# A change to a kernel

A Trainium2 kernel in raw Bass. Each change is traced through the code before it is run; then its result is given, and at the end why.

## The inputs

The reference program's inputs, by name, type and shape:

~~~text
x: float32 [4, 256, 256]
fside_BxSxS_0: float32 [4, 256, 256]
cond_512: float32 [4, 64]
L0_cond_w: float32 [256]
L0_cond_u: float32 [256]
L0_ffn_Wr: float32 [256, 8]
L0_ffn_We: float32 [8, 256, 256]
L0_ffn_be: float32 [8, 256]
L1_cond_w: float32 [256]
L1_cond_u: float32 [256]
L1_ffn_Wr: float32 [8, 256]
L1_ffn_Wg: float32 [8, 176, 256]
L1_ffn_Wu: float32 [8, 176, 256]
L1_ffn_Wd: float32 [8, 256, 176]
L2_cond_w: float32 [256]
L2_cond_u: float32 [256]
L2_ffn_gate_w: float32 [256, 8]
L2_ffn_w1: float32 [8, 256, 128]
L2_ffn_b1: float32 [8, 128]
L2_ffn_w2: float32 [8, 128, 256]
L2_ffn_b2: float32 [8, 256]
L2_ffn_shared_w1: float32 [256, 256]
L2_ffn_shared_b1: float32 [256]
L2_ffn_shared_w2: float32 [256, 256]
L2_ffn_shared_b2: float32 [256]
L3_cond_w: float32 [256]
L3_cond_u: float32 [256]
L3_ffn_gate_w: float32 [60, 256]
L3_ffn_shared_gate_w: float32 [1, 256]
L3_ffn_w13: float32 [60, 352, 256]
L3_ffn_w2: float32 [60, 256, 176]
L3_ffn_se_gate_up_w: float32 [1408, 256]
L3_ffn_se_down_w: float32 [256, 704]
~~~

## The kernel

This version passes the check below. Parts that the changes do not touch are left out, as marked.

~~~python
from contextlib import ExitStack
import numpy as np
import concourse.bass as bass
from concourse import mybir
# ... lines 5 to 10 stand in the diff
ACT = mybir.ActivationFunctionType
AX = mybir.AxisListType
B, T, C = 4, 256, 256
N = B * T
KC = C // P
TT = N // P
HALF = 512
LAYERS = 4
SEGS = KC * B
E = 8
# ... lines 21 to 25 left out
E3, K3 = 60, 4
ISH = 704
# ... lines 28 to 35 stand in the diff
            return ctx.enter_context(nc.sbuf_tensor(name, shape, dt))
        def sem(name):
            return ctx.enter_context(nc.semaphore(name))
        xT = sb("xT", [P, KC, N])
        kv = sb("kv", [P, KC, N])
# ... lines 41 to 47 stand in the diff
        yT = sb("yT", [P, KC, N])
        ident = sb("ident", [P, P])
        identb = sb("identb", [P, P], BF16)
        tri = sb("tri", [P, 3, P], BF16)
        sel = sb("sel", [P, E + CH1 + CH2 + 1, P], BF16)
        iota = sb("iota", [P, P])
        pcol = sb("pcol", [P, 1])
        scanmask1 = sb("scanmask1", [P, E * 2 * TT])
        scanmask3 = sb("scanmask3", [P, E3 * TT])
        tbl8 = sb("tbl8", [P, TT])
        wu = sb("wu", [P, 2, LAYERS, KC])
        cond = sb("cond", [P, B, 64])
        tf = sb("tf", [P, B])
        tfhalf = sb("tfhalf", [P, B])
        tfout = sb("tfout", [P, B])
        tfout8 = sb("tfout8", [P, SEGS])
# ... lines 64 to 75 stand in the diff
        biasp = sb("biasp", [P, 2, 3, C], BF16)
        biasr = sb("biasr", [P, 2, C])
# ... lines 78 to 83 left out
        gates = sb("gates", [P, TT, E + 1])
        g3 = sb("g3", [P, TT, P], BF16)
        gT = sb("gT", [P, N], BF16)
        lg = sb("lg", [P, TT, E3 + 1])
        mx = sb("mx", [P, TT, 8])
# ... lines 89 to 100 stand in the diff
        tincl = sb("tincl", [P, E3])
        tbase = sb("tbase", [P, E3])
        ones60 = sb("ones60", [P, E3])
# ... lines 104 to 119 stand in the diff
        hT3 = sb("hT3", [IH, 2, 2 * P])
        o3 = sb("o3", [P, RING, C])
# ... lines 122 to 124 left out
        w13 = [tile[:, 0:KC * 2 * I1] for tile in weights3]
        w2 = [tile[0:IH, KC * 2 * I1:KC * 2 * I1 + 2 * C] for tile in weights3]
# ... lines 127 to 135 stand in the diff
        ps_w = ctx.enter_context(nc.psum_tensor("ps_w", [P, HALF], F32))
        ps_m = ctx.enter_context(nc.psum_tensor("ps_m", [P, HALF], F32))
        ps_wb = ps_w[:, :].bitcast(BF16)
        in_cond, in_w, in_kv, in_x = sem("in_cond"), sem("in_w"), sem("in_kv"), sem("in_x")
        in_const = sem("in_const")
        tf_sum, tf_sig, tf_ready = sem("tf_sum"), sem("tf_sig"), sem("tf_ready")
# ... lines 142 to 153 stand in the diff
        class Ffn:
            def __init__(self, name, chunks):
                self.n = chunks
                self.w_in = [sem(f"{name}_w_in0"), sem(f"{name}_w_in1")]
                self.g_done = sem(f"{name}_g_done")
                self.u_done = sem(f"{name}_u_done")
                self.w_done = sem(f"{name}_w_done")
                self.g_read = sem(f"{name}_g_read")
# ... lines 162 to 168 left out
        onehots, tok_ps, tok_ready = sem("onehots"), sem("tok_ps"), sem("tok_ready")
        sgate_in, sgate_out = sem("sgate_in"), sem("sgate_out")
        w13_tile = [sem(f"w13_tile{r}") for r in range(RING)]
        w2_tile = [sem(f"w2_tile{r}") for r in range(RING)]
        x_tile = [sem(f"x_tile{r}") for r in range(RING)]
        o_tile = [sem(f"o_tile{r}") for r in range(RING)]
        tcol, xt_ps, xt_sb = sem("tcol"), sem("xt_ps"), sem("xt_sb")
        gu_ps, sg_sb, h_sb = sem("gu_ps"), sem("sg_sb"), sem("h_sb")
# ... lines 177 to 183 stand in the diff
            body(0, 0)
            body(1, 1)
            with eng.Fori(1, looped) as i:
                body(2 * i, 0)
                body(2 * i + 1, 1)
            for j in range(2 * looped, n):
# ... lines 190 to 195 stand in the diff
        @block.sync
        def _(sp):
            sp.dma_start(cond[:, :, :], t["cond"].rearrange("b d -> (b d)").partition_broadcast(P)
# ... lines 199 to 212 stand in the diff
                sp.dma_start(bias[r:r + E + 1, 1, :], t["b2"]).then_inc(bias_in, 16)
            def load_chunks(f, src, width):
                def body(j, slot):
                    if not (isinstance(j, int) and j < 2):
                        sp.wait_ge(f.h_used, 2 * j - 2)
                    sp.dma_start(wring[:, slot, 0:width],
                                 src[bass.ds(j * P, P), :]).then_inc(f.w_in[slot], 16)
# ... lines 220 to 247 left out
            with sp.Fori(0, TT) as i:
                sp.wait_ge(fin_ready, i + 1)
                sp.dma_start(t["out"][bass.ds(i * P, P), :],
                             fin[:, bass.ds(i, 1), :].rearrange("p a c -> p (a c)")).then_inc(out_done, 16)
            sp.wait_ge(out_done, 16 * TT)
        @block.tensor
        def _(pe):
# ... lines 255 to 262 stand in the diff
                last.then_inc(lg_done, 1)
            def turn_gates(l):
                pe.wait_ge(gate_split, l + 1)
                for k in range(TT):
                    last = nc.tensor.transpose(ps_wb[:, k * P:(k + 1) * P], g3[:, k, :], identb[:, :])
                last.then_inc(gT_ps, 1)
                pe.wait_ge(gT_ready, l + 1)
# ... lines 270 to 302 left out
            def gated(f, has_up, row_of, opened):
# ... lines 304 to 311 left out
                def body(j, slot):
                    for h in range(2):
# ... lines 314 to 323 left out
                        if has_up:
                            if not start:
                                pe.wait_ge(f.u_read, q)
                            for k in range(KC):
                                last = mm(ps_u[:, :], wring[:, slot, C + k * P:C + (k + 1) * P],
                                          yT[:, k, h * HALF:(h + 1) * HALF], start=(k == 0), stop=(k == KC - 1))
                            last.then_inc(f.u_done, 1)
                        spread(f, q, row_of(j), h)
                        if not start:
                            down(q - 1, j if h else j - 1, slot if h else 1 - slot, 1 - h,
                                 isinstance(q, int) and q == 2 * f.n - 1)
                n = f.n
                over_pairs(pe, n, body, last_peeled=True)
# ... lines 337 to 345 stand in the diff
            turn_gates(2)
            add_bias(1)
            gated(f2, False, lambda j: j + (E + CH1), True)
            router(3, router3, E3 + 1)
            for k in range(TT):
                for c in range(KC):
                    last = nc.tensor.transpose(ps_acc[:, k // 4, (k % 4) * C + c * P:(k % 4) * C + (c + 1) * P],
# ... lines 353 to 368 stand in the diff
            xt_bank = [ps_acc[:, 0, 0:C], ps_acc[:, 0, HALF:HALF + C]]
            gu_bank = [ps_acc[:, 1, 0:2 * I1], ps_acc[:, 1, HALF:HALF + 2 * I1]]
# ... lines 371 to 423 left out
                for r in range(RING):
                    tile_step(RING * i + r, r, i)
# ... lines 426 to 431 stand in the diff
                if k >= 2:
                    pe.wait_ge(fin_ready, k - 1)
                for c in range(KC):
                    last = nc.tensor.transpose([ps_g, ps_u][k % 2][:, c * P:(c + 1) * P],
                                               xT[:, c, k * P:(k + 1) * P], ident[:, :])
                last.then_inc(xo_ps, 1)
# ... lines 438 to 456 stand in the diff
                for n, (c, h) in enumerate(QUARTERS):
                    if l:
                        act.wait_ge(x_upd, 4 * (l - 1) + n + 1)
                    fn(quarter(yT, c, h), quarter(xT, c, h), ACT.Sigmoid).then_inc(y_sig, 1)
            def softmax_exp(n, tile):
                act.wait_ge(exp_in, n)
                fn(tile, tile, ACT.Exp).then_inc(exp_out, 1)
            def copy_gT(l):
                act.wait_ge(gT_ps, l + 1)
                nc.scalar.copy(gT[:, :], ps_wb).then_inc(gT_ready, 1)
            def activate(f, func, bias_of, skip_u):
                def body(j, slot):
                    if bias_of:
                        nc.scalar.copy(b1_col[:, slot:slot + 1], b1[:, bass.ds(j, 1)]).then_inc(b1_ready, 1)
                    for h in range(2):
# ... lines 472 to 479 left out
                        fn(act_h[:, h, :], ps_g[:, :], func, **kw).then_inc(f.g_read, 1)
                over_pairs(act, f.n, body)
# ... lines 482 to 489 stand in the diff
            softmax_exp(3, small[:, 0, :])
            copy_gT(2)
            activate(f2, ACT.Gelu, True, True)
            input_sigmoid(3)
            for k in range(4):
                act.wait_ge(yt_ps, k + 1)
                nc.scalar.copy(y_tok[:, 2 * k:2 * k + 2, :].rearrange("p k c -> p (k c)"),
# ... lines 497 to 504 stand in the diff
            def tile_step(j, r, lap):
                static = isinstance(j, int)
# ... lines 507 to 526 left out
            act.wait_ge(tok_ready, 1)
            nc.scalar.copy(xgT[:, 0, :], xt_bank[0]).then_inc(xt_sb, 1)
# ... lines 529 to 531 left out
            with act.Fori(2, n_loop) as i:
                for r in range(RING):
# ... lines 534 to 551 stand in the diff
                if not (isinstance(j, int) and j < RING):
                    pool.wait_ge(xt_ps, j - RING + 1)
                nc.gpsimd.tensor_copy(tok_col[:, r:r + 1], tok_i[:, bass.ds(j, 1)]).then_inc(tcol, 1)
                pool.wait_ge(tcol, j + 1)
                pool.nop(nofuse=True)
                nc.gpsimd.indirect_dma_start(
                    xg[:, r, :], None, t["y_rows"],
                    bass.IndirectOffsetOnAxis(ap=tok_col[:, r:r + 1], axis=0)).then_inc(x_tile[r], 16)
# ... lines 560 to 578 left out
        def _(dve):
            v = nc.vector
            n_steps = [0]
            def link(ins):
                n_steps[0] += 1
                ins.then_inc(dve_step, 1)
                dve.wait_ge(dve_step, n_steps[0])
            def go(ins):
                n_steps[0] += 1
                ins.then_inc(dve_step, 1)
            def split(hi, mid, lo, whole, rest, done):
                link(v.tensor_copy(hi, whole))
                link(v.tensor_tensor(rest, whole, hi, ALU.subtract))
# ... lines 592 to 674 stand in the diff
                split(g3[:, :, 0:n], g3[:, :, GCOLS:GCOLS + n], g3[:, :, 2 * GCOLS:2 * GCOLS + n],
                      gates[:, :, 0:n], r1[:, :, 0:n], gate_split)
            def weigh(out, k, w, n_exp):
                return v.tensor_tensor(out, oh[:, k, :, 0:n_exp], w.unsqueeze(2).broadcast_to([P, TT, n_exp]),
                                       ALU.mult)
# ... lines 680 to 688 stand in the diff
                link(v.tensor_tensor(small[:, 3, :], small[:, 0, :], small[:, 2, :], ALU.mult))
                go(weigh(r1[:, :, 0:E], 0, small[:, 2, :], E))
# ... lines 691 to 714 stand in the diff
                    dve.wait_ge(f0.w_done, q + 1)
                    if not (isinstance(q, int) and q < 2):
                        dve.wait_ge(f0.h_used, q - 1)
# ... lines 718 to 724 stand in the diff
                    for h in range(2):
                        q = 2 * j + h
                        dve.wait_ge(f.g_read, q + 1)
                        src = act_h[:, h, :]
                        if has_up:
# ... lines 730 to 732 left out
                            v.tensor_tensor(prod_h[:, h, :], act_h[:, h, :], ps_u[:, :], ALU.mult).then_inc(f.u_read, 1)
                            dve.wait_ge(f.u_read, q + 1)
                            src = prod_h[:, h, :]
                        dve.wait_ge(f.w_done, q + 1)
                        if not (isinstance(q, int) and q < 2):
# ... lines 738 to 744 stand in the diff
                    for slot in range(2):
                        body(2 * i + slot, slot, None if l_mix is None else 2 * i + (slot - 2))
                if f.n % 2:
                    body(f.n - 1, 0, None)
# ... lines 749 to 767 stand in the diff
            link(v.tensor_scalar(cum[:, 0:n1], cum[:, 0:n1], float(CAP), None, ALU.is_le))
            for k in range(2):
                link(weigh([r1, r2][k][:, :, 0:E], k, small[:, 3 + k, :], E))
                link(v.tensor_tensor([r1, r2][k][:, :, 0:E], [r1, r2][k][:, :, 0:E],
                                     cum[:, 0:n1].rearrange("p (e k) -> p k e", e=E)[:, k * TT:(k + 1) * TT, :],
# ... lines 773 to 847 stand in the diff
                static = isinstance(j, int)
                if not static or j < MAXTILES:
# ... lines 850 to 852 left out
                    v.tensor_tensor(h3[:, r % 2, :], sg3[:, r % 2, :], gu_bank[r % 2][:, I1:2 * I1],
                                    ALU.mult).then_inc(h_sb, 1)
# ... lines 855 to 888 left out
def kernel(**inputs):
# ... lines 890 to 893 left out
    def channel_major(x):
        return np.ascontiguousarray(x.reshape(-1, KC, P).transpose(2, 1, 0))
# ... lines 896 to 912 left out
    routers = np.stack([cols(a["L0_ffn_Wr"]), cols(a["L1_ffn_Wr"].T), cols(a["L2_ffn_gate_w"])], 1)
# ... lines 914 to 920 stand in the diff
        expert = np.full(P, min(row, E))
        if E <= j < E + CH1:
            expert = (P * (j - E) + q) // I1
        for part in range(3):
            sel[part * GCOLS + expert, j, q] = 1
    n1, n3 = 2 * TT, TT
# ... lines 927 to 933 stand in the diff
        "scanmask3": np.tile((np.arange(E3 * n3) % n3 > 0).astype(f32), (P, 1)),
        "tbl8": np.tile((P * np.arange(TT)).astype(f32), (P, 1)),
# ... lines 936 to 955 left out
~~~

## The check

Each version is built for the chip and then run in the instruction-level simulator with its race detector on. The run must end, and the outputs must be finite and agree with the reference within bounds. A version can fail by a data race, a semaphore race, a deadlock, NaN or inf, wrong values, a read of memory that it has not written, or a refusal by the build. The simulator fills memory that was never written with NaN and refuses most reads of bytes that still belong to an earlier tile.

## Change 1, to the kernel above

~~~diff
--- before.py
+++ after.py
@@ -5,6 +5,7 @@
 P = 128
 F32 = mybir.dt.float32
 BF16 = mybir.dt.bfloat16
+F16 = mybir.dt.float16
 I32 = mybir.dt.int32
 U32 = mybir.dt.uint32
 ALU = mybir.AluOpType
@@ -28,8 +29,10 @@
 CH3 = -(-ISH // P)
 IH = I1 // 2
 MAXTILES = E3 + (K3 * N - E3) // P
+TILE_COLS = MAXTILES + MAXTILES % 2
 RING = 6
-M_STEPS = 11
+SUMS = 6
+QUOT = 3
 def build(nc, t):
     with ExitStack() as ctx:
         def sb(name, shape, dt=F32):
@@ -41,7 +44,6 @@
         ek = sb("ek", [P, KC, N])
         ekv = sb("ekv", [P, KC, N])
         euk = sb("euk", [P, LAYERS, KC, N])
-        cnum = sb("cnum", [P, 2, KC, N])
         ekr = sb("ekr", [P, KC, N])
         ekvr = sb("ekvr", [P, KC, N])
         mix = sb("mix", [P, KC, N])
@@ -64,12 +66,13 @@
         ew = sb("ew", [P, LAYERS, KC])
         base_decay = sb("base_decay", [P, LAYERS, KC])
         decay = sb("decay", [P, LAYERS, SEGS])
-        nf = sb("nf", [P, T])
-        nb = sb("nb", [P, T])
-        num = sb("num", [P, T])
-        df = sb("df", [P, T])
-        db = sb("db", [P, T])
-        rden = sb("rden", [P, T])
+        nf = sb("nf", [P, 2, T])
+        nb = sb("nb", [P, 2, T])
+        df = sb("df", [P, 2, T])
+        db = sb("db", [P, 2, T])
+        rden = sb("rden", [P, 2, T])
+        now_d = sb("now_d", [P, T])
+        now_n = sb("now_n", [P, T])
         routers = sb("routers", [P, 3, KC, E])
         router3 = sb("router3", [P, KC, E3 + 1])
         bias = sb("bias", [P, 2, C])
@@ -89,12 +92,15 @@
         ix = sb("ix", [P, TT, 8], U32)
         ixf = sb("ixf", [P, K3, TT])
         small = sb("small", [P, 8, TT])
-        oh = sb("oh", [P, K3, TT, E3])
-        ohb = sb("ohb", [P, 2 * TT, E], BF16)
+        sum_e = sb("sum_e", [P, TT])
+        rsum_e = sb("rsum_e", [P, TT])
+        oh = sb("oh", [P, K3, TT, E3], BF16)
+        ex = sb("ex", [P, TT, E3 + K3])
+        iota16 = sb("iota16", [P, P], F16)
+        token = sb("token", [P, TT])
+        slots4 = sb("slots4", [P, K3, TT, E3])
         r1 = sb("r1", [P, TT, E3])
         r2 = sb("r2", [P, TT, E3])
-        r3 = sb("r3", [P, TT, E3])
-        mask3 = sb("mask3", [P, TT, E3], BF16)
         tot = sb("tot", [P, E3 * TT])
         cum = sb("cum", [P, E3 * TT])
         tiles3 = sb("tiles3", [P, E3])
@@ -104,16 +110,11 @@
         te_f = sb("te_f", [P, 1])
         te_i = sb("te_i", [P, 1], I32)
         te_row = sb("te_row", [1, P], I32)
-        rank_k = sb("rank_k", [P, K3, TT])
-        base_k = sb("base_k", [P, K3, TT])
-        rank_i = sb("rank_i", [P, 3, K3 * TT], I32)
-        rank_f = sb("rank_f", [P, 3, K3 * TT])
-        slot_f = sb("slot_f", [P, K3 * TT])
+        place_i = sb("place_i", [P, 2, K3 * TT], I32)
+        place_f = sb("place_f", [P, 3, K3 * TT])
         slot_i = sb("slot_i", [P, K3 * TT], I32)
-        tok_f = sb("tok_f", [P, P])
         tok_i = sb("tok_i", [P, P], I32)
         tok_col = sb("tok_col", [P, RING], I32)
-        slot_cols = sb("slot_cols", [P, 2 * K3], I32)
         xgT = sb("xgT", [P, 2, C])
         sg3 = sb("sg3", [P, 2, I1])
         h3 = sb("h3", [P, 2, I1])
@@ -127,9 +128,9 @@
         yk = euk[:, :, :, :].rearrange("p l c (k t) -> p (l c k) t", t=C)
         fin = mix[:, :, :].rearrange("p c (k t) -> p (c k) t", t=C)
         y_tok = euk[:, 2, :, :].rearrange("p c (k t) -> p (c k) t", t=C)
-        def onehot_place(tile):
-            return tile.rearrange("p c n -> p (c n)").bitcast(BF16).rearrange("p (k m) -> p k m", m=P)
-        in_tile, of_tile, of_tile_t = onehot_place(cnum[:, 0]), onehot_place(cnum[:, 1]), onehot_place(ekr[:, :, :])
+        in_tile = (ekr[:, :, :].rearrange("p c n -> p (c n)").bitcast(F16)
+                   .rearrange("p (k m) -> p k m", m=P))
+        of_tile = sb("of_tile", [P, K3 * TT, TILE_COLS], F16)
         ps_acc = ctx.enter_context(nc.psum_tensor("ps_acc", [P, KC, N], F32))
         ps_g = ctx.enter_context(nc.psum_tensor("ps_g", [P, HALF], F32))
         ps_u = ctx.enter_context(nc.psum_tensor("ps_u", [P, HALF], F32))
@@ -142,12 +143,13 @@
         dec_act, dec_ready = sem("dec_act"), sem("dec_ready")
         kmin, ek_ready, ekv_ready, ukmin, euk_ready = (sem("kmin"), sem("ek_ready"), sem("ekv_ready"),
                                                        sem("ukmin"), sem("euk_ready"))
-        c_step, m_step = sem("c_step"), sem("m_step")
+        blank = sem("blank")
+        scan_step, sum_step, m_step = sem("scan_step"), sem("sum_step"), sem("m_step")
         b1_ready = sem("b1_ready")
         x_upd, y_sig, y_ready = sem("x_upd"), sem("y_sig"), sem("y_ready")
         lg_done = sem("lg_done")
         dve_step = sem("dve_step")
-        bias_zero, bias_in, bias_split = sem("bias_zero"), sem("bias_in"), sem("bias_split")
+        bias_in, bias_split = sem("bias_in"), sem("bias_split")
         exp_in, exp_out = sem("exp_in"), sem("exp_out")
         rank_in, rank_done = sem("rank_in"), sem("rank_done")
         gate_split, gT_ps, gT_ready = sem("gate_split"), sem("gT_ps"), sem("gT_ready")
@@ -177,7 +179,7 @@
         ht_ps, ht_sb, o_ps, o_sb = sem("ht_ps"), sem("ht_sb"), sem("o_ps"), sem("o_sb")
         yk_in = [sem(f"yk_in{r}") for r in range(8)]
         x_final, xo_ps, fin_ready, out_done = sem("x_final"), sem("xo_ps"), sem("fin_ready"), sem("out_done")
-        scol, comb_step = sem("scol"), sem("comb_step")
+        comb_step = sem("comb_step")
         block = ctx.enter_context(nc.Block())
         def over_pairs(eng, n, body, last_peeled=False):
             looped = n // 2 - (1 if last_peeled and n % 2 == 0 else 0)
@@ -190,6 +192,8 @@
                 body(j, j % 2)
         def seg(tile, s):
             return tile.rearrange("p c (b t) -> p (c b) t", t=T)[:, bass.ds(s, 1), :].rearrange("p a t -> p (a t)")
+        def by_seq(rows):
+            return rows.rearrange("p (b t) -> p b t", t=T)
         QUARTERS = [(c, h) for h in range(2) for c in range(KC)]
         def quarter(tile, c, h):
             return tile[:, c, h * HALF:(h + 1) * HALF]
@@ -199,14 +203,13 @@
                          .rearrange("p (b d) -> p b d", b=B)).then_inc(in_cond, 16)
             sp.dma_start(wu[:, :, :, :], t["wu"]).then_inc(in_w, 16)
             sp.dma_start(kv[:, :, :], t["kvT"]).then_inc(in_kv, 16)
-            sp.dma_start(ekvr[:, :, :], t["kvrT"]).then_inc(in_kv, 16)
             sp.dma_start(xT[:, :, :], t["xT"]).then_inc(in_x, 16)
             consts = [(ident, "ident"), (identb, "identb"), (tri, "tri"), (sel, "sel"), (iota, "iota"),
                       (pcol, "pcol"), (scanmask1, "scanmask1"), (scanmask3, "scanmask3"), (tbl8, "tbl8"),
                       (routers, "routers"), (router3, "router3"), (b1, "b1")]
             for tile, name in consts:
                 sp.dma_start(tile[:], t[name]).then_inc(in_const, 16)
-            sp.wait_ge(bias_zero, 1)
+            sp.wait_ge(blank, 1)
             for part in range(3):
                 r = part * GCOLS
                 sp.dma_start(bias[r:r + E, 0, :], t["be"]).then_inc(bias_in, 16)
@@ -255,8 +258,9 @@
             mm = nc.tensor.matmul
             pe.wait_ge(in_const, 16 * 12)
             def router(l, w, n):
-                pe.wait_ge(y_ready, 4 * (l + 1))
                 for k in range(TT):
+                    if k % (TT // 2) == 0:
+                        pe.wait_ge(y_ready, 4 * l + (2 if k == 0 else 4))
                     for c in range(KC):
                         last = mm(ps_m[:, k * n:(k + 1) * n], yT[:, c, k * P:(k + 1) * P], w[:, c, :],
                                   start=(c == 0), stop=(c == KC - 1))
@@ -337,9 +341,11 @@
                 down(2 * n - 1, n - 1, (n - 1) % 2, 1, True)
             router(1, routers[:, 1], E)
             pe.wait_ge(rank_in, 1)
-            mm(ps_g[:, 0:2 * TT * E], tri[:, 0, :], ohb[:, :, :].rearrange("p k e -> p (k e)"), start=True, stop=True)
-            mm(ps_u[:, 0:2 * TT * E], tri[:, 2, :], ohb[:, :, :].rearrange("p k e -> p (k e)"),
-               start=True, stop=True).then_inc(rank_done, 1)
+            for ps, kind in ((ps_g, 0), (ps_u, 2)):
+                for k in range(2):
+                    last = mm(ps[:, k * TT * E:(k + 1) * TT * E], tri[:, kind, :], oh[:, k, :, 0:E],
+                              start=True, stop=True)
+            last.then_inc(rank_done, 1)
             turn_gates(1)
             gated(f1, True, lambda j: j + E, False)
             router(2, routers[:, 2], E)
@@ -353,16 +359,15 @@
                                                yT[:, c, k * P:(k + 1) * P], ident[:, :])
                 if k % 2:
                     last.then_inc(yt_ps, 1)
-            pe.wait_ge(rank_in, 2)
-            mm(ps_g[:, 0:TT * E3], tri[:, 1, :], mask3[:, :, :].rearrange("p k e -> p (k e)"), start=True, stop=True)
-            mm(ps_u[:, 0:TT * E3], tri[:, 2, :], mask3[:, :, :].rearrange("p k e -> p (k e)"),
-               start=True, stop=True).then_inc(rank_done, 1)
-            turn_gates(3)
-            pe.wait_ge(onehots, 1)
+            for k in range(K3):
+                pe.wait_ge(rank_in, 2 + k)
+                for ps, kind in ((ps_g, 1), (ps_u, 2)):
+                    last = mm(ps[:, 0:TT * E3], tri[:, kind, :], oh[:, k, :, :].rearrange("p t e -> p (t e)"),
+                              start=(k == 0), stop=(k == K3 - 1))
+            last.then_inc(rank_done, 1)
             for k in range(K3 * TT):
-                mm(ps_m[:, 0:P], in_tile[:, k, :], of_tile[:, k, :], start=(k == 0), stop=(k == K3 * TT - 1))
-            for k in range(K3 * TT):
-                last = mm(ps_m[:, P:2 * P], in_tile[:, k, :], of_tile_t[:, k, :], start=(k == 0),
+                pe.wait_ge(onehots, k + 1)
+                last = mm(ps_m[:, 0:TILE_COLS], in_tile[:, k, :], of_tile[:, k, :], start=(k == 0),
                           stop=(k == K3 * TT - 1))
             last.then_inc(tok_ps, 1)
             pe.wait_ge(tok_ready, 1)
@@ -426,6 +431,7 @@
             for j in range(RING * n_loop, MAXTILES + 2):
                 tile_step(j, j % RING, j // RING)
             pe.wait_ge(o_sb, MAXTILES)
+            turn_gates(3)
             gated(f3, True, lambda j: E + CH1 + CH2, False)
             pe.wait_ge(x_final, 4)
             for k in range(TT):
@@ -438,19 +444,22 @@
         @block.scalar
         def _(act):
             fn = nc.scalar.activation
-            act.wait_ge(in_const, 16 * 12)
+            act.wait_ge(tf_sum, 1)
+            fn(tf[:, :], tf[:, :], ACT.Sigmoid).then_inc(tf_sig, 1)
             act.wait_ge(in_w, 16)
             fn(ew[:, :, :], wu[:, 0], ACT.Exp).then_inc(dec_act, 1)
             act.wait_ge(dec_act, 1)
             fn(base_decay[:, :, :], ew[:, :, :], ACT.Exp, scale=-1.0).then_inc(dec_act, 1)
-            act.wait_ge(kmin, 2)
-            fn(ek[:, :, :], ek[:, :, :], ACT.Exp).then_inc(ek_ready, 1)
-            fn(ekr[:, :, :], ekr[:, :, :], ACT.Exp).then_inc(ek_ready, 1)
-            for l in range(LAYERS):
+            for c in range(KC):
+                act.wait_ge(kmin, c + 1)
+                fn(ek[:, c, :], ek[:, c, :], ACT.Exp).then_inc(ek_ready, 1)
+            for c in range(KC):
+                act.wait_ge(ek_ready, c + 1)
+                nc.scalar.copy(by_seq(ekr[:, c, :]), by_seq(ek[:, c, :])[:, :, ::-1]).then_inc(ek_ready, 1)
+            def exp_euk(l):
                 act.wait_ge(ukmin, l + 1)
                 fn(euk[:, l], euk[:, l], ACT.Exp).then_inc(euk_ready, 1)
-            act.wait_ge(tf_sum, 1)
-            fn(tf[:, :], tf[:, :], ACT.Sigmoid).then_inc(tf_sig, 1)
+            exp_euk(0)
             def input_sigmoid(l):
                 if l == 0:
                     act.wait_ge(in_x, 16)
@@ -482,8 +491,10 @@
             input_sigmoid(0)
             softmax_exp(1, small[:, 0, :])
             copy_gT(0)
+            for l in range(1, LAYERS):
+                exp_euk(l)
             input_sigmoid(1)
-            softmax_exp(2, lg[:, :, 0:E])
+            softmax_exp(2, ex[:, :, 0:E + 2])
             copy_gT(1)
             activate(f1, ACT.Silu, False, False)
             input_sigmoid(2)
@@ -497,8 +508,7 @@
                                ps_acc[:, k // 2, (k % 2) * HALF:(k % 2 + 1) * HALF]).then_inc(yt_sb, 1)
             act.wait_ge(sgate_in, 1)
             fn(gates[:, :, 0], small[:, 7, :], ACT.Sigmoid).then_inc(sgate_out, 1)
-            softmax_exp(4, lg[:, :, 0:E3])
-            copy_gT(3)
+            softmax_exp(4, ex[:, :, :])
             xt_bank = [ps_acc[:, 0, 0:C], ps_acc[:, 0, HALF:HALF + C]]
             gu_bank = [ps_acc[:, 1, 0:2 * I1], ps_acc[:, 1, HALF:HALF + 2 * I1]]
             o_bank = [ps_w[:, 0:C], ps_m[:, 0:C]]
@@ -534,18 +544,39 @@
                     tile_step(RING * i + r, r, i)
             for j in range(RING * n_loop, MAXTILES + 3):
                 tile_step(j, j % RING, j // RING)
+            copy_gT(3)
             activate(f3, ACT.Silu, False, False)
         @block.gpsimd
         def _(pool):
+            for tile, value in ((bias, 0.0), (g3, 0.0), (gates, 1.0), (ones60, 1.0)):
+                nc.gpsimd.memset(tile[:], value).then_inc(blank, 1)
+            def sums(l, s, par):
+                g = SEGS * l + s
+                tt = nc.gpsimd.tensor_tensor
+                if not (isinstance(g, int) and g == 0):
+                    pool.wait_ge(sum_step, SUMS * g)
+                    pool.nop(nofuse=True)
+                tt(now_d[:, :], seg(euk[:, l], s), seg(ek, s), ALU.subtract).then_inc(sum_step, 1)
+                pool.wait_ge(sum_step, SUMS * g + 1)
+                pool.nop(nofuse=True)
+                tt(now_n[:, :], now_d[:, :], seg(kv, s), ALU.mult).then_inc(sum_step, 1)
+                pool.wait_ge(scan_step, 4 * g + 2)
+                tt(nf[:, par, :], nf[:, par, :], nb[:, par, :], ALU.add).then_inc(sum_step, 1)
+                pool.wait_ge(sum_step, SUMS * g + 3)
+                tt(nf[:, par, :], nf[:, par, :], now_n[:, :], ALU.add).then_inc(sum_step, 1)
+                pool.wait_ge(scan_step, 4 * g + 4)
+                tt(df[:, par, :], df[:, par, :], db[:, par, :], ALU.add).then_inc(sum_step, 1)
+                pool.wait_ge(sum_step, SUMS * g + 5)
+                tt(df[:, par, :], df[:, par, :], now_d[:, :], ALU.add).then_inc(sum_step, 1)
+            pool.wait_ge(ek_ready, KC)
             for l in range(LAYERS):
                 pool.wait_ge(euk_ready, l + 1)
                 if l == 0:
-                    pool.wait_ge(ek_ready, 1)
-                if l >= 2:
-                    pool.wait_ge(m_step, M_STEPS * SEGS * (l - 1))
-                nc.gpsimd.tensor_tensor(euk[:, l], euk[:, l], ek[:, :, :], ALU.subtract).then_inc(c_step, 1)
-                pool.wait_ge(c_step, 2 * l + 1)
-                nc.gpsimd.tensor_tensor(cnum[:, l % 2], euk[:, l], kv[:, :, :], ALU.mult).then_inc(c_step, 1)
+                    sums(0, 0, 0)
+                    sums(0, 1, 1)
+                with pool.Fori(1 if l == 0 else 0, SEGS // 2) as i:
+                    for par in range(2):
+                        sums(l, 2 * i + par, par)
             pool.wait_ge(tok_ready, 1)
             pool.wait_ge(yt_out, 16)
             def gather(j, r):
@@ -592,83 +623,80 @@
                 link(v.tensor_copy(mid, rest))
                 link(v.tensor_tensor(rest, rest, mid, ALU.subtract))
                 v.tensor_copy(lo, rest).then_inc(done, 1)
-            dve.wait_ge(in_kv, 32)
-            v.tensor_scalar(ek[:, :, :], kv[:, :, :], 30.0, None, ALU.min).then_inc(kmin, 1)
-            v.tensor_scalar(ekr[:, :, :], ekvr[:, :, :], 30.0, None, ALU.min).then_inc(kmin, 1)
+            dve.wait_ge(in_cond, 16)
+            v.tensor_reduce(tf[:, :], cond[:, :, :], AX.X, ALU.add).then_inc(tf_sum, 1)
+            dve.wait_ge(in_kv, 16)
+            for c in range(KC):
+                v.tensor_scalar(ek[:, c, :], kv[:, c, :], 30.0, None, ALU.min).then_inc(kmin, 1)
             dve.wait_ge(in_w, 16)
-            for l in range(LAYERS):
+            def exponent(l):
                 for c in range(KC):
                     ins = v.tensor_scalar(euk[:, l, c], kv[:, c], wu[:, 1, l, c:c + 1], 30.0, ALU.add, ALU.min)
                 ins.then_inc(ukmin, 1)
-            dve.wait_ge(in_cond, 16)
-            v.tensor_reduce(tf[:, :], cond[:, :, :], AX.X, ALU.add).then_inc(tf_sum, 1)
-            go(v.memset(g3[:, :, :], 0.0))
-            go(v.memset(gates[:, :, :], 1.0))
-            go(v.memset(ones60[:, :], 1.0))
-            v.memset(bias[:, :, :], 0.0).then_inc(bias_zero, 1)
+            exponent(0)
             dve.wait_ge(tf_sig, 1)
-            link(v.tensor_scalar(tfhalf[:, :], tf[:, :], 0.5, 0.5, ALU.mult, ALU.add))
+            go(v.tensor_scalar(tfhalf[:, :], tf[:, :], 0.5, 0.5, ALU.mult, ALU.add))
             link(v.tensor_scalar(tfout[:, :], tf[:, :], 0.2, 0.8, ALU.mult, ALU.add))
             dve.wait_ge(dec_act, 2)
             for l in range(LAYERS):
                 for c in range(KC):
-                    link(v.tensor_scalar(decay[:, l, c * B:(c + 1) * B], tfhalf[:, :], base_decay[:, l, c:c + 1],
-                                         None, ALU.mult))
-            dve.wait_ge(ek_ready, 2)
-            go(v.tensor_tensor(ekv[:, :, :], ek[:, :, :], kv[:, :, :], ALU.mult))
-            link(v.tensor_tensor(ekvr[:, :, :], ekr[:, :, :], ekvr[:, :, :], ALU.mult))
-            def numerator(l, s, n):
+                    go(v.tensor_scalar(decay[:, l, c * B:(c + 1) * B], tfhalf[:, :], base_decay[:, l, c:c + 1],
+                                       None, ALU.mult))
+            for c in range(KC):
+                (go if c < KC - 1 else link)(v.tensor_copy(tfout8[:, c * B:(c + 1) * B], tfout[:, :]))
+            for c in range(KC):
+                dve.wait_ge(ek_ready, c + 1)
+                go(v.tensor_tensor(ekv[:, c, :], ek[:, c, :], kv[:, c, :], ALU.mult))
+            for c in range(KC):
+                dve.wait_ge(ek_ready, KC + c + 1)
+                (go if c < KC - 1 else link)(v.tensor_tensor(
+                    by_seq(ekvr[:, c, :]), by_seq(ekr[:, c, :]), by_seq(kv[:, c, :])[:, :, ::-1], ALU.mult))
+            def scans(l, s, par):
+                g = SEGS * l + s
+                if not (isinstance(g, int) and g < 2):
+                    dve.wait_ge(m_step, QUOT * (g - 1))
                 dec = decay[:, l, bass.ds(s, 1)].to_broadcast([P, T])
-                v.tensor_tensor_scan(nf[:, :], dec, seg(ekv, s), 0.0, ALU.mult, ALU.add).then_inc(m_step, 1)
-                v.tensor_tensor_scan(nb[:, ::-1], dec, seg(ekvr, s), 0.0, ALU.mult, ALU.add).then_inc(m_step, 1)
-                dve.wait_ge(m_step, n + 2)
-                v.tensor_tensor(nf[:, :], nf[:, :], nb[:, :], ALU.add).then_inc(m_step, 1)
-                dve.wait_ge(m_step, n + 3)
-                v.tensor_tensor(num[:, :], nf[:, :], seg(cnum[:, l % 2], s), ALU.add).then_inc(m_step, 1)
-            def denominator(l, s, n):
-                dec = decay[:, l, bass.ds(s, 1)].to_broadcast([P, T])
-                v.tensor_tensor_scan(df[:, :], dec, seg(ek, s), 0.0, ALU.mult, ALU.add).then_inc(m_step, 1)
-                v.tensor_tensor_scan(db[:, ::-1], dec, seg(ekr, s), 0.0, ALU.mult, ALU.add).then_inc(m_step, 1)
-                dve.wait_ge(m_step, n + 6)
-                v.tensor_tensor(df[:, :], df[:, :], db[:, :], ALU.add).then_inc(m_step, 1)
-                dve.wait_ge(m_step, n + 7)
-                v.tensor_tensor(df[:, :], df[:, :], seg(euk[:, l], s), ALU.add).then_inc(m_step, 1)
-                dve.wait_ge(m_step, n + 8)
-                v.tensor_scalar(df[:, :], df[:, :], 1e-8, None, ALU.max).then_inc(m_step, 1)
-                dve.wait_ge(m_step, n + 9)
-                v.reciprocal(rden[:, :], df[:, :]).then_inc(m_step, 1)
-                dve.wait_ge(m_step, n + 10)
-                v.scalar_tensor_tensor(seg(mix, s), num[:, :], tfout8[:, bass.ds(s, 1)], rden[:, :],
+                for out, src in ((nf[:, par, :], ekv), (nb[:, par, ::-1], ekvr),
+                                 (df[:, par, :], ek), (db[:, par, ::-1], ekr)):
+                    v.tensor_tensor_scan(out, dec, seg(src, s), 0.0, ALU.mult, ALU.add).then_inc(scan_step, 1)
+            def quotient(l, s, par):
+                g = SEGS * l + s
+                dve.wait_ge(sum_step, SUMS * (g + 1))
+                v.tensor_scalar(df[:, par, :], df[:, par, :], 1e-8, None, ALU.max).then_inc(m_step, 1)
+                dve.wait_ge(m_step, QUOT * g + 1)
+                v.reciprocal(rden[:, par, :], df[:, par, :]).then_inc(m_step, 1)
+                dve.wait_ge(m_step, QUOT * g + 2)
+                v.scalar_tensor_tensor(seg(mix, s), nf[:, par, :], tfout8[:, bass.ds(s, 1)], rden[:, par, :],
                                        ALU.mult, ALU.mult).then_inc(m_step, 1)
-            for c in range(KC):
-                link(v.tensor_copy(tfout8[:, c * B:(c + 1) * B], tfout[:, :]))
-            dve.wait_ge(c_step, 2)
-            with dve.Fori(0, SEGS) as s:
-                numerator(0, s, M_STEPS * s)
-                denominator(0, s, M_STEPS * s)
-            dve.wait_ge(bias_in, 16 * 6)
-            split(biasp[:, :, 0], biasp[:, :, 1], biasp[:, :, 2], bias[:, :, :], biasr[:, :, :], bias_split)
+            scans(0, 0, 0)
+            scans(0, 1, 1)
+            with dve.Fori(0, SEGS // 2 - 1) as i:
+                for par in range(2):
+                    quotient(0, 2 * i + par, par)
+                    scans(0, 2 * i + (2 + par), par)
+            for par in range(2):
+                quotient(0, SEGS - 2 + par, par)
             def input_of(l, prev):
-                if prev is not None:
-                    dve.wait_ge(prev.h_used, 2 * prev.n)
-                    for c, h in QUARTERS:
+                for n, (c, h) in enumerate(QUARTERS):
+                    if prev is not None:
+                        dve.wait_ge(prev.h_used, 2 * prev.n - 1 + h)
                         v.tensor_tensor(quarter(xT, c, h), quarter(xT, c, h), quarter(ps_acc, c, h),
                                         ALU.add).then_inc(x_upd, 1)
-                dve.wait_ge(m_step, M_STEPS * SEGS * (l + 1))
+                dve.wait_ge(m_step, QUOT * SEGS * (l + 1))
                 for n, (c, h) in enumerate(QUARTERS):
                     dve.wait_ge(y_sig, 4 * l + n + 1)
                     v.tensor_tensor(quarter(yT, c, h), quarter(yT, c, h), quarter(mix, c, h),
                                     ALU.mult).then_inc(y_ready, 1)
-            def top8(values, n_exp):
+            def top8(values):
                 for k in range(TT):
                     (go if k < TT - 1 else link)(v.max(mx[:, k, :], values[:, k, :]))
+            def top8_index(values):
                 for k in range(TT):
                     (go if k < TT - 1 else link)(v.max_index(ix[:, k, :], mx[:, k, :], values[:, k, :]))
-            def one_hots(choices, n_exp):
+            def one_hots(choices, n_exp, count):
+                link(v.tensor_copy(ixf[:, 0:choices, :], ix[:, :, 0:choices].rearrange("p t k -> p k t")))
                 for k in range(choices):
-                    (go if k < choices - 1 else link)(v.tensor_copy(ixf[:, k, :], ix[:, :, k]))
-                for k in range(choices):
-                    (go if k < choices - 1 else link)(v.tensor_tensor(
+                    count(v.tensor_tensor(
                         oh[:, k, :, 0:n_exp], iota[:, 0:n_exp].unsqueeze(1).broadcast_to([P, TT, n_exp]),
                         ixf[:, k, :].unsqueeze(2).broadcast_to([P, TT, n_exp]), ALU.is_equal))
             def split_gates(l, n):
@@ -680,9 +708,10 @@
             def route_top2(l, n_exp_round):
                 dve.wait_ge(lg_done, l + 1)
                 link(v.tensor_copy(lg[:, :, 0:E], ps_m[:, 0:TT * E].rearrange("p (k e) -> p k e", e=E)))
-                top8(lg[:, :, 0:E], E)
+                top8(lg[:, :, 0:E])
                 v.tensor_tensor(small[:, 0, :], mx[:, :, 1], mx[:, :, 0], ALU.subtract).then_inc(exp_in, 1)
-                one_hots(2, E)
+                top8_index(lg[:, :, 0:E])
+                one_hots(2, E, link)
                 dve.wait_ge(exp_out, n_exp_round)
                 link(v.tensor_scalar(small[:, 1, :], small[:, 0, :], 1.0, None, ALU.add))
                 link(v.reciprocal(small[:, 2, :], small[:, 1, :]))
@@ -691,24 +720,33 @@
                 link(weigh(r2[:, :, 0:E], 1, small[:, 3, :], E))
                 link(v.tensor_tensor(gates[:, :, 0:E], r1[:, :, 0:E], r2[:, :, 0:E], ALU.add))
                 split_gates(l, E + 1)
-            def softmax(n_exp, n_exp_round):
-                link(v.tensor_reduce(small[:, 0, :], lg[:, :, 0:n_exp], AX.X, ALU.max))
-                v.tensor_tensor(lg[:, :, 0:n_exp], lg[:, :, 0:n_exp],
-                                small[:, 0, :].unsqueeze(2).broadcast_to([P, TT, n_exp]),
-                                ALU.subtract).then_inc(exp_in, 1)
+            def softmax_in(n_exp, choices):
+                top = mx[:, :, 0:1]
+                go(v.tensor_tensor(ex[:, :, 0:n_exp], lg[:, :, 0:n_exp], top.broadcast_to([P, TT, n_exp]),
+                                   ALU.subtract))
+                v.tensor_tensor(ex[:, :, n_exp:n_exp + choices], mx[:, :, 0:choices],
+                                top.broadcast_to([P, TT, choices]), ALU.subtract).then_inc(exp_in, 1)
+                go_exp = n_steps[0]
+                dve.wait_ge(dve_step, go_exp)
+            def softmax_out(n_exp, choices, first, n_exp_round):
                 dve.wait_ge(exp_out, n_exp_round)
-                link(v.tensor_reduce(small[:, 1, :], lg[:, :, 0:n_exp], AX.X, ALU.add))
-                link(v.reciprocal(small[:, 2, :], small[:, 1, :]))
-                link(v.tensor_tensor(lg[:, :, 0:n_exp], lg[:, :, 0:n_exp],
-                                     small[:, 2, :].unsqueeze(2).broadcast_to([P, TT, n_exp]), ALU.mult))
-            def mix_part(l, s, part):
-                if part == 0:
-                    numerator(l, s, M_STEPS * s + M_STEPS * SEGS * l)
-                else:
-                    denominator(l, s, M_STEPS * s + M_STEPS * SEGS * l)
+                link(v.tensor_reduce(sum_e[:, :], ex[:, :, 0:n_exp], AX.X, ALU.add))
+                link(v.reciprocal(rsum_e[:, :], sum_e[:, :]))
+                link(v.tensor_tensor(small[:, first:first + choices, :],
+                                     ex[:, :, n_exp:n_exp + choices].rearrange("p t k -> p k t"),
+                                     rsum_e[:, :].unsqueeze(1).broadcast_to([P, choices, TT]), ALU.mult))
+            def mix_part(l, s, slot, part):
+                (scans if part == 0 else quotient)(l, s, slot)
             input_of(0, None)
+            dve.wait_ge(blank, 4)
+            dve.wait_ge(in_const, 16 * 12)
+            go(v.tensor_copy(iota16[:, :], iota[:, :]))
+            link(v.tensor_scalar(token[:, :], tbl8[:, :], pcol[:, 0:1], None, ALU.add))
+            dve.wait_ge(bias_in, 16 * 6)
+            split(biasp[:, :, 0], biasp[:, :, 1], biasp[:, :, 2], bias[:, :, :], biasr[:, :, :], bias_split)
             route_top2(0, 1)
-            dve.wait_ge(c_step, 4)
+            for l in range(1, LAYERS):
+                exponent(l)
             def weigh_input(e, slot):
                 for h in range(2):
                     q = 2 * e + h
@@ -718,7 +756,7 @@
                     v.tensor_tensor(hid[:, h, :, :], yT[:, :, h * HALF:(h + 1) * HALF],
                                     ps_w[:, :].unsqueeze(1).broadcast_to([P, KC, HALF]),
                                     ALU.mult).then_inc(f0.h_ready, 1)
-                    mix_part(1, e, h)
+                    mix_part(1, e, slot, h)
             over_pairs(dve, E, weigh_input)
             def gated_units(f, has_up, l_mix):
                 def body(j, slot, mixing):
@@ -738,7 +776,7 @@
                             dve.wait_ge(f.h_used, q - 1)
                         v.tensor_tensor(hid[:, h, 0, :], src, ps_w[:, :], ALU.mult).then_inc(f.h_ready, 1)
                         if mixing is not None:
-                            mix_part(l_mix, mixing, h)
+                            mix_part(l_mix, mixing, slot, h)
                 body(0, 0, None)
                 body(1, 1, None)
                 with dve.Fori(1, f.n // 2) as i:
@@ -749,19 +787,17 @@
             input_of(1, f0)
             dve.wait_ge(lg_done, 2)
             link(v.tensor_copy(lg[:, :, 0:E], ps_m[:, 0:TT * E].rearrange("p (k e) -> p k e", e=E)))
-            softmax(E, 2)
-            top8(lg[:, :, 0:E], E)
-            one_hots(2, E)
-            v.tensor_copy(ohb[:, :, :].rearrange("p (k t) e -> p k t e", k=2),
-                          oh[:, 0:2, :, 0:E]).then_inc(rank_in, 1)
-            for k in range(2):
-                go(v.tensor_copy(small[:, 3 + k, :], mx[:, :, k]))
+            top8(lg[:, :, 0:E])
+            softmax_in(E, 2)
+            top8_index(lg[:, :, 0:E])
+            one_hots(2, E, go)
+            v.nop().then_inc(rank_in, 1)
+            softmax_out(E, 2, 3, 2)
             dve.wait_ge(rank_done, 1)
             n1 = 2 * TT * E
             by_e = "p (k e) -> p e k"
             link(v.tensor_copy(tot[:, 0:n1].rearrange("p (e k) -> p e k", e=E), ps_u[:, 0:n1].rearrange(by_e, e=E)))
             link(v.tensor_tensor_scan(cum[:, 0:n1], scanmask1[:, :], tot[:, 0:n1], 0.0, ALU.mult, ALU.add))
-            link(v.tensor_tensor(cum[:, 0:n1], cum[:, 0:n1], tot[:, 0:n1], ALU.subtract))
             link(v.tensor_tensor(cum[:, 0:n1].rearrange("p (e k) -> p e k", e=E),
                                  cum[:, 0:n1].rearrange("p (e k) -> p e k", e=E),
                                  ps_g[:, 0:n1].rearrange(by_e, e=E), ALU.add))
@@ -773,75 +809,53 @@
                                      ALU.mult))
             link(v.tensor_tensor(gates[:, :, 0:E], r1[:, :, 0:E], r2[:, :, 0:E], ALU.add))
             split_gates(1, E + 1)
-            dve.wait_ge(c_step, 6)
             gated_units(f1, True, 2)
             input_of(2, f1)
             route_top2(2, 3)
-            dve.wait_ge(c_step, 8)
             gated_units(f2, False, 3)
             input_of(3, f2)
             dve.wait_ge(lg_done, 4)
             link(v.tensor_copy(lg[:, :, :], ps_m[:, 0:TT * (E3 + 1)].rearrange("p (k e) -> p k e", e=E3 + 1)))
             v.tensor_copy(small[:, 7, :], lg[:, :, E3]).then_inc(sgate_in, 1)
-            softmax(E3, 4)
-            dve.wait_ge(sgate_out, 1)
-            split_gates(3, 1)
-            top8(lg[:, :, 0:E3], E3)
-            for k in range(K3):
-                go(v.tensor_copy(small[:, k, :], mx[:, :, k]))
-            one_hots(K3, E3)
-            link(v.tensor_tensor(r1[:, :, :], oh[:, 0], oh[:, 1], ALU.add))
-            link(v.tensor_tensor(r2[:, :, :], oh[:, 2], oh[:, 3], ALU.add))
-            v.tensor_tensor(mask3[:, :, :], r1[:, :, :], r2[:, :, :], ALU.add).then_inc(rank_in, 1)
+            top8(lg[:, :, 0:E3])
+            top8_index(lg[:, :, 0:E3])
+            one_hots(K3, E3, lambda ins: ins.then_inc(rank_in, 1))
+            softmax_in(E3, K3)
             dve.wait_ge(rank_done, 2)
             link(v.tensor_copy(tot[:, :].rearrange("p (e k) -> p e k", e=E3),
                                ps_u[:, 0:TT * E3].rearrange("p (k e) -> p e k", e=E3)))
             link(v.tensor_tensor_scan(cum[:, :], scanmask3[:, :], tot[:, :], 0.0, ALU.mult, ALU.add))
             cume = cum[:, :].rearrange("p (e k) -> p e k", e=E3)
-            link(v.tensor_tensor(r3[:, :, :].rearrange("p k e -> p (k e)").rearrange("p (e k) -> p e k", e=E3),
-                                 cume[:, :, TT - 1:TT].broadcast_to([P, E3, TT]),
+            over = r1[:, :, :].rearrange("p k e -> p (k e)").rearrange("p (e k) -> p e k", e=E3)
+            link(v.tensor_tensor(over, cume[:, :, TT - 1:TT].broadcast_to([P, E3, TT]),
                                  tbl8[:, :].unsqueeze(1).broadcast_to([P, E3, TT]), ALU.is_gt))
-            link(v.tensor_reduce(tiles3[:, :], r3[:, :, :].rearrange("p k e -> p (k e)")
-                                 .rearrange("p (e k) -> p e k", e=E3), AX.X, ALU.add))
+            link(v.tensor_reduce(tiles3[:, :], over, AX.X, ALU.add))
             link(v.tensor_tensor_scan(tincl[:, :], ones60[:, :], tiles3[:, :], 0.0, ALU.mult, ALU.add))
-            link(v.tensor_tensor(tbase[:, :], tincl[:, :], tiles3[:, :], ALU.subtract))
-            link(v.tensor_scalar(r3[:, 0, :], tincl[:, :], pcol[:, 0:1], None, ALU.is_le))
-            link(v.tensor_reduce(te_f[:, :], r3[:, 0, :], AX.X, ALU.add))
+            go(v.tensor_tensor(tbase[:, :], tincl[:, :], tiles3[:, :], ALU.subtract))
+            link(v.tensor_scalar(r2[:, 0, :], tincl[:, :], pcol[:, 0:1], None, ALU.is_le))
+            link(v.tensor_reduce(te_f[:, :], r2[:, 0, :], AX.X, ALU.add))
             v.tensor_scalar(te_i[:, :], te_f[:, :], float(E3 - 1), None, ALU.min).then_inc(te_ready, 1)
-            link(v.tensor_tensor(cum[:, :], cum[:, :], tot[:, :], ALU.subtract))
-            link(v.tensor_tensor(r1[:, :, :], cum[:, :].rearrange("p (e k) -> p k e", e=E3),
+            link(v.scalar_tensor_tensor(r1[:, :, :], tbase[:, :].unsqueeze(1).broadcast_to([P, TT, E3]), float(P),
+                                        cum[:, :].rearrange("p (e k) -> p k e", e=E3), ALU.mult, ALU.add))
+            link(v.tensor_tensor(r2[:, :, :], r1[:, :, :],
                                  ps_g[:, 0:TT * E3].rearrange("p (k e) -> p k e", e=E3), ALU.add))
-            for k in range(K3):
-                link(v.tensor_tensor(r2[:, :, :], oh[:, k], r1[:, :, :], ALU.mult))
-                link(v.tensor_reduce(rank_k[:, k, :], r2[:, :, :], AX.X, ALU.add))
-                link(v.tensor_tensor(r2[:, :, :], oh[:, k], tbase[:, :].unsqueeze(1).broadcast_to([P, TT, E3]),
-                                     ALU.mult))
-                link(v.tensor_reduce(base_k[:, k, :], r2[:, :, :], AX.X, ALU.add))
-            rk = rank_k[:, :, :].rearrange("p k t -> p (k t)")
-            bk = base_k[:, :, :].rearrange("p k t -> p (k t)")
-            link(v.tensor_copy(rank_i[:, 0, :], rk))
-            go(v.tensor_scalar(rank_i[:, 1, :], rank_i[:, 0, :], 7, None, ALU.arith_shift_right))
-            link(v.tensor_scalar(rank_i[:, 2, :], rank_i[:, 0, :], P - 1, None, ALU.bitwise_and))
-            go(v.tensor_copy(rank_f[:, 1, :], rank_i[:, 1, :]))
-            link(v.tensor_copy(rank_f[:, 2, :], rank_i[:, 2, :]))
-            link(v.tensor_tensor(rank_f[:, 0, :], rank_f[:, 1, :], bk, ALU.add))
-            link(v.scalar_tensor_tensor(slot_f[:, :], rank_f[:, 0, :], float(P), rank_f[:, 2, :],
-                                        ALU.mult, ALU.add))
-            link(v.tensor_copy(slot_i[:, :], slot_f[:, :]))
-            kt = K3 * TT
-            link(v.tensor_tensor(in_tile[:, :, :], iota[:, :].unsqueeze(1).broadcast_to([P, kt, P]),
-                                 rank_f[:, 2, :].unsqueeze(2).broadcast_to([P, kt, P]), ALU.is_equal))
-            link(v.tensor_tensor(of_tile_t[:, :, :], iota[:, :].unsqueeze(1).broadcast_to([P, kt, P]),
-                                 rank_f[:, 0, :].unsqueeze(2).broadcast_to([P, kt, P]), ALU.is_equal))
-            link(v.tensor_scalar(of_tile[:, :, :], of_tile_t[:, :, :], pcol[:, 0:1], None, ALU.mult))
-            v.tensor_tensor(of_tile_t[:, :, :].rearrange("p (k t) a -> p k t a", k=K3),
-                            of_tile_t[:, :, :].rearrange("p (k t) a -> p k t a", k=K3),
-                            iota[:, 0:TT].unsqueeze(1).unsqueeze(3).broadcast_to([P, K3, TT, P]),
-                            ALU.mult).then_inc(onehots, 1)
+            link(v.tensor_tensor(slots4[:, :, :, :], oh[:, :, :, :],
+                                 r2[:, :, :].unsqueeze(1).broadcast_to([P, K3, TT, E3]), ALU.mult))
+            link(v.tensor_reduce(place_f[:, 0, :], slots4[:, :, :, :].rearrange("p k t e -> p (k t) e"),
+                                 AX.X, ALU.add))
+            link(v.tensor_copy(slot_i[:, :], place_f[:, 0, :]))
+            go(v.tensor_scalar(place_i[:, 0, :], slot_i[:, :], 7, None, ALU.arith_shift_right))
+            link(v.tensor_scalar(place_i[:, 1, :], slot_i[:, :], P - 1, None, ALU.bitwise_and))
+            link(v.tensor_copy(place_f[:, 1:3, :], place_i[:, :, :]))
+            for k in range(K3 * TT):
+                go(v.tensor_scalar(in_tile[:, k, :], iota16[:, :], place_f[:, 2, k:k + 1], None, ALU.is_equal))
+                v.tensor_scalar(of_tile[:, k, :], iota16[:, 0:TILE_COLS], place_f[:, 1, k:k + 1],
+                                token[:, k % TT:k % TT + 1], ALU.is_equal, ALU.mult).then_inc(onehots, 1)
             dve.wait_ge(tok_ps, 1)
-            link(v.tensor_copy(tok_f[:, :], ps_m[:, 0:P]))
-            link(v.scalar_tensor_tensor(tok_f[:, :], ps_m[:, P:2 * P], float(P), tok_f[:, :], ALU.mult, ALU.add))
-            v.tensor_copy(tok_i[:, :], tok_f[:, :]).then_inc(tok_ready, 1)
+            v.tensor_copy(tok_i[:, 0:TILE_COLS], ps_m[:, 0:TILE_COLS]).then_inc(tok_ready, 1)
+            softmax_out(E3, K3, 0, 4)
+            dve.wait_ge(sgate_out, 1)
+            split_gates(3, 1)
             gu_bank = [ps_acc[:, 1, 0:2 * I1], ps_acc[:, 1, HALF:HALF + 2 * I1]]
             ht_bank = [ps_g[0:IH, 0:2 * P], ps_u[0:IH, 0:2 * P]]
             def tile_step(j, r):
@@ -914,7 +928,7 @@
     router3 = np.concatenate([cols(a["L3_ffn_gate_w"].T), cols(a["L3_ffn_shared_gate_w"].T)], 2)
     f32, bf16 = np.float32, ml_dtypes.bfloat16
     q = np.arange(P)
-    tri = np.stack([q[:, None] <= q, q[:, None] < q, np.ones((P, P), bool)], 1).astype(bf16)
+    tri = np.stack([-1.0 * (q[:, None] > q), -1.0 * (q[:, None] >= q), np.ones((P, P))], 1).astype(bf16)
     rows = list(range(E)) + [0] * CH1 + list(range(CH2)) + [0]
     sel = np.zeros((P, len(rows), P), bf16)
     for j, row in enumerate(rows):
@@ -927,7 +941,6 @@
     arrays = {
         "cond": a["cond_512"], "wu": np.stack(w_u).transpose(3, 0, 1, 2),
         "kvT": channel_major(a["fside_BxSxS_0"]), "xT": channel_major(a["x"]),
-        "kvrT": channel_major(a["fside_BxSxS_0"][:, ::-1]),
         "ident": np.eye(P, dtype=f32), "identb": np.eye(P, dtype=bf16), "tri": tri, "sel": sel,
         "iota": np.tile(q.astype(f32), (P, 1)), "pcol": q.astype(f32)[:, None],
         "scanmask1": np.tile((np.arange(E * n1) % n1 > 0).astype(f32), (P, 1)),
~~~

### Trace

1. The diff, in order:
- F16, TILE_COLS, SUMS=6 and QUOT=3 are added. `cnum` goes. nf, nb, df, db and rden get two slots, and now_d/now_n are new.
- `oh` turns BF16. ex, iota16, token, slots4, place_i/place_f and of_tile are new. `in_tile` aliases `ekr`.
- Semaphores blank, scan_step and sum_step replace bias_zero and c_step.
- SP drops the kvrT load and waits on `blank`.
- PE: router waits in halves. Rank matmuls read `oh` (banks ps_g, ps_u). Token matmuls go one by one on `onehots`. turn_gates(3) moves after the tiles.
- ACT: the in_const wait goes, ekr becomes a reversed copy of ek, exp_euk(1..3) moves, copy_gT(3) moves.
- Pool: memsets, and `sums`.
- DVE: scans/quotient, input_of by halves, softmax over `ex`, new placement arithmetic. The host changes `tri`.

2. Space: cnum frees 2*2*1024*4 = 16384 bytes. of_tile takes 32*92*2 = 5888 and slots4 takes 4*8*60*4 = 7680, while `oh` halves from 7680 to 3840. MAXTILES = 60 + 4036//128 = 91, so TILE_COLS = 92. Growth is no concern.

3. Does Pool's `sums` agree with DVE's counters? Segment g=0: now_d brings sum_step to 1, now_n to 2. `wait_ge(scan_step, 4*g + 2)` admits nf+nb after two scans. sum_step 3 admits the add of now_n, then scan_step 4 and sum_step 5 admit the df adds, ending at 6. The quotient waits for 6. For g=1 the wait of 6 protects now_d. For g=31 the wait is 186 and the end is 192.

4. Are the slots reused safely? `scans` at g=2 waits m_step 3, the end of quotient 0, which itself waited for sum_step 6. In the layer-0 Fori at i=2, par=1, scans g=7 waits 18, and quotient 5 ends at 18. In weigh_input slot is e%2, and in gated_units mixing is `2*i + (slot-2)`, so parity agrees with Pool's par. Closed by `dve.wait_ge(m_step, QUOT * (g - 1))`.

5. First writers. ekr is written from ek after ek_ready c+1, and ekvr waits KC+c+1. The last ekvr is a `link`, which covers ekv, decay and tfout8 through the dve_step count. Pool reads ek after ek_ready KC, and kv is loaded by then through kmin. bias is memset first, and SP waits `blank` 1; DVE waits `blank` 4 before gates and g3. ACT reads b1 only after gT_ps, which PE raises after in_const.

6. Can euk for layers 1 to 3 deadlock? DVE issues exponent(1..3) after route_top2(0,1), whose gate_split lets PE send gT_ps. ACT then passes copy_gT(0) and runs the exps, and Pool follows. None of the exps needs a later DVE step. No cycle.

7. input_of by halves: the wait for h=0 is h_used 2n-1, the count after down(2n-2), whose half is 0. quarter(c,h) of ps_acc is bank 2c+h, so down(2n-1) in banks 1 and 3 does not meet reads of banks 0 and 2. The bodies of `down` are left out. The printed call `down(q - 1, ..., 1 - h, ...)` fits this count. The router's y_ready 4l+2 covers both c of tokens 0 to 511, which k=0..3 read.

8. Layer 1 ranks. `one_hots(2, E, go)` first links the ixf copy, then issues two tensor_tensor writes of oh[:, 0] and oh[:, 1] through `go`. `go` increments dve_step and does not wait. Next comes `v.nop().then_inc(rank_in, 1)`. PE does `pe.wait_ge(rank_in, 1)` and reads `oh[:, k, :, 0:E]`. Does rank_in's increment show that the oh writes are complete?

9. The Trainium skill's PSUM page says a nop is a sequencer instruction: the sequencer waits for prior instructions to be dispatched, not completed, so an increment on a trailing nop is not a completion signal. The VectorE page likewise lists a `NOP` among instructions the sequencer handles alone. Is there a wait between the writes and the nop? The last DVE wait ahead of them is the link after the ixf copy, one or two dve_step counts too low. The two `go` increments go to dve_step, on which PE never waits.

10. Does some other chain order the read? PE's earlier events are router(1), which raised lg_done 2; nothing later from DVE reaches PE except rank_in. softmax_out follows the nop and signals nothing to PE before these matmuls. The old code put the increment on an engine instruction, `v.tensor_copy(ohb...).then_inc(rank_in, 1)`, which fires on completion. So at least oh[:, 1], and possibly oh[:, 0], has a DVE write and a PE read with no order between them.

11. Layer 3 differs: `one_hots(K3, E3, lambda ins: ins.then_inc(rank_in, 1))` puts each increment on its own write, reaching 2 to 5, and PE waits `2 + k`. That is ordered. softmax_in's exp_in is on an engine instruction behind the first ex write in the strict FIFO, so it also holds.

12. Remaining arithmetic: tri kind 0 is -(q > m), so inclusive cum plus it gives the inclusive rank that `is_le` CAP wants. Kind 1 is -(q >= m), giving an exclusive rank for slots. Two start=True matmuls per bank in layer 1 use disjoint columns and accumulate nothing. Tokens up to 1023 are exact in fp16. in_tile needs 32*128*2 = 8192 bytes, the size of ekr, whose last reader is scans(3,7), before input_of(3).

13. Token matmuls: each of_tile write increments onehots, and the in_tile `go` sits ahead of it in FIFO order on the engine. ps_m was last read by the lg copy. turn_gates(3) overwrites ps_w after o_sb 91, and ACT reaches copy_gT(3) after its own tile steps. No cycle appears.

14. Weighing: the pipeline of scans and sums closes, and so does the halved input_of. The one open place is rank_in's first increment, carried by a nop that does not wait for the DVE pipe. It is met in layer 1 on every schedule as an unordered pair on `oh`. The forecast is a data race report between the DVE one-hot write and the PE rank matmul. The remaining doubt is whether the detector treats that nop as ordered behind the engine's work.

Verdict before the run: it fails with a data race (chance of passing: 17 in 100).

### Result

The version failed with a data race.

~~~text
RaceCondition: Single-core race (core 0)
READ(oh) without proper synchronization with prior op WRITE(oh) which is DVE instruction #227, but this READ is only synchronized with DVE instructions through #226.
Prior Instruction I-3363 : DVE TensorTensor wait:S[dve_step]>=71 out=[dt.bfloat16@oh_set:[[1920, 128], [60, 8], [1, 8]]] in=[dt.float32@iota_set:[[128, 128], [0, 8], [1, 8]], dt.float32@ixf_set:[[32, 128], [1, 8], [0, 8]]] op=AluOpType.is_equal  update:S[dve_step]++1
Current Instruction I-820 :  PE Matmult wait:S[rank_in]>=1 out=[dt.float32@ps_g_set:[[512, 128], [1, 64]]] in=[dt.bfloat16@oh_set:[[1920, 128], [60, 8], [1, 8]], dt.bfloat16@tri_set:[[384, 128], [1, 128]]] start_tensor_calc=True stop_tensor_calc=True tile_size=(128, 128) tile_position=(0, 0) 
~~~

## Trying a fix

Steps 8 to 10 found this fault. DVE #227, `I-3363`, writes `oh[:, 0]`; PE `I-820` reads it after `rank_in` >= 1, which the nop raises, and is synchronized only through #226. Each one-hot write must raise `rank_in` itself, and the PE must count both.

~~~diff
--- before.py
+++ after.py
@@ -341,5 +341,5 @@
                 down(2 * n - 1, n - 1, (n - 1) % 2, 1, True)
             router(1, routers[:, 1], E)
-            pe.wait_ge(rank_in, 1)
+            pe.wait_ge(rank_in, 2)
             for ps, kind in ((ps_g, 0), (ps_u, 2)):
                 for k in range(2):
@@ -361,5 +361,5 @@
                     last.then_inc(yt_ps, 1)
             for k in range(K3):
-                pe.wait_ge(rank_in, 2 + k)
+                pe.wait_ge(rank_in, 3 + k)
                 for ps, kind in ((ps_g, 1), (ps_u, 2)):
                     last = mm(ps[:, 0:TT * E3], tri[:, kind, :], oh[:, k, :, :].rearrange("p t e -> p (t e)"),
@@ -791,6 +791,5 @@
             softmax_in(E, 2)
             top8_index(lg[:, :, 0:E])
-            one_hots(2, E, go)
-            v.nop().then_inc(rank_in, 1)
+            one_hots(2, E, lambda ins: ins.then_inc(rank_in, 1))
             softmax_out(E, 2, 3, 2)
             dve.wait_ge(rank_done, 1)
~~~

Layer 1 now raises `rank_in` to 2 on completion of its two writes, and layer 3 raises it to 3 through 6, matching `3 + k`. The links in `softmax_out` still cover the later DVE reads of `oh`, and `n_steps` stays in step with `dve_step`. No space is added. The main risk is a second fault in the new sums, the placement arithmetic or a left-out line, which the early stop hid. Chance of passing: 74 in 100.

The patched version passed the check.

The run confirms that increments on the two writes, counted by PE, close the race, and no second fault appears; the patched version was not run on a chip. This is a cure: the nop goes, the layer 1 writes count on `rank_in` in place of `dve_step`, two wait counts rise, and PE still reads `oh` directly. The try says "Each one-hot write must raise `rank_in` itself, and the PE must count both". One increment on the second write should also do, by queue order, as `exp_in` does for `ex`; no run tested that.

## Why change 1 failed

The deciding rule is on the Trainium skill's PSUM page: a nop runs on the sequencer, which waits for earlier instructions to be dispatched, not completed. Before the change, the increment sat on the `tensor_copy` into `ohb`, an engine instruction, and fired when that copy completed. A chip could be harmed: by that page's rule PE may read `oh` before the writes land and compute ranks from old one-hots (not run).

The trace in hindsight. Steps 8 to 10 decided it. The message settles the doubt in step 14: the detector does not count the nop as ordered behind the engine's writes. It also settles the "possibly oh[:, 0]" of step 10: the reported write carries the wait of the link and so is `oh[:, 0]`, and with PE synchronized only through #226 both writes are open. Step 11's claims for layer 3 and `exp_in` fit the patched version, which keeps both forms and passes. Step 7 rested partly on the left-out bodies of `down`, and the pass bears it out.

To carry over. When a change moves a cross-engine increment from a producing instruction to a trailing `nop`, check whether that queue waits for the producers to complete before the nop; if it does not, the increment proves only dispatch.
